# A change to a kernel

A Trainium2 kernel in raw Bass. Each change is traced through the code before it is run; then its result is given, and at the end why.

## The inputs

From the reference program:

~~~python
kernel_name = 'mk_conv_attn_hybrid_d2_conv_nchw256_r2_dcbaa4'
~~~

The reference program's inputs, by name, type and shape:

~~~text
x: float32 [4, 128, 32, 32]
L0_conv_Wq: float32 [16, 128]
L0_conv_bq: float32 [16]
L0_conv_Wk: float32 [16, 128]
L0_conv_bk: float32 [16]
L0_conv_Wv: float32 [128, 128]
L0_conv_bv: float32 [128]
L0_conv_gamma: float32 [1]
L1_attn_qkv_w: float32 [128, 2048]
L1_attn_qkv_b: float32 [2048]
L1_attn_lunchbox: float32 [128, 32]
L1_attn_proj_w: float32 [1024, 128]
L1_attn_proj_b: float32 [128]
L1_ffn_router_w: float32 [8, 128]
L1_ffn_w1: float32 [8, 341, 128]
L1_ffn_w2: float32 [8, 128, 341]
L1_ffn_w3: float32 [8, 341, 128]
~~~

## The kernel

This version passes the check below. Parts that the changes do not touch are left out, as marked.

~~~python
from contextlib import ExitStack
import concourse.bass as bass
from concourse import mybir
ALU = mybir.AluOpType
ACT = mybir.ActivationFunctionType
AX_X = mybir.AxisListType.X
F32 = mybir.dt.float32
F32R = mybir.dt.float32r
BF16 = mybir.dt.bfloat16
I32 = mybir.dt.int32
P = 128
C_IDENT = 0
# ... lines 13 to 16 left out
FFN_MAX = 72
# ... lines 18 to 22 left out
class Uses:
    def __init__(self, filled, drained, order):
        self.filled, self.drained = filled, drained
        self.at = {use: n for n, use in enumerate(order)}
        assert len(self.at) == len(order)
    def before(self, i, use, n=0):
        return self.at[use, i, n] + 1
    def after(self, i, use, n=0):
        return self.at[use, i, n] + 2
    def full(self, i, use, n=0):
        return self.at[use, i, n] + 1
def conv_attn_moe_kernel(nc, x, cst, tri, tokid, pad_ids, wqk, bqk, wvT, bvB, gammaB, wq, bq, lunch, wvD, bvD, wp, bpB,
                         routerT, w13, w2T, out):
    IMAGES, C, N = x.shape
    TILES = N // P
    TOKENS = IMAGES * N
    DQK = 16
    STACK = 4 * DQK
    HEADS = wp.shape[1]
    EXPERTS = routerT.shape[1]
    HID2 = w13.shape[2]
    HID = HID2 // 2
    CHUNK = -(-HID // 3)
# ... lines 46 to 50 left out
    XW = C + 4
# ... lines 52 to 57 left out
    HALF = N // 2
    VCOLS = C + 1
# ... lines 60 to 62 left out
    y_dram = nc.dram_tensor("y_dram", [RESULTS, C], F32, kind="Internal").ap()
    with ExitStack() as ctx:
# ... lines 65 to 68 left out
        def sem(name):
            return ctx.enter_context(nc.semaphore(name))
# ... lines 71 to 73 left out
        wvT_s = sb("wvT_s", [P, C])
        vec_s = sb("vec_s", [P, 2])
# ... lines 76 to 79 left out
        wvD_s = sb("wvD_s", [P, HEADS, C])
        wv_hi = sb("wv_hi", [P, HEADS * C], F32R)
        wv_lo = sb("wv_lo", [P, HEADS * C], F32R)
# ... lines 83 to 85 left out
        bpB_s = sb("bpB_s", [P, C])
# ... lines 87 to 93 left out
        xc = sb("xc", [P, N])
        qk_sum = sb("qk_sum", [P, N])
        qk_hi = sb("qk_hi", [P, N], F32R)
        q_stack = sb("q_stack", [STACK + 2, N], F32R)
        k_stack = sb("k_stack", [STACK + 2, N], F32R)
        gbv = sb("gbv", [P, C])
        v_ext = sb("v_ext", [P, TILES, VCOLS])
        xt = sb("xt", [P, TILES, C])
        row_max2 = sb("row_max2", [P, TILES, 2])
        neg_max = sb("neg_max", [P, TILES])
        neg_max_hi = sb("neg_max_hi", [P, TILES], F32R)
        max_cols = sb("max_cols", [P, TILES, STACK + 2])
        probs = sb("probs", [P, TILES, N])
        rden = sb("rden", [P, TILES])
        t1 = sb("t1", [P, TILES, C])
        stats = sb("stats", [P, TILES, 6])
        mean_var = sb("mean_var", [P, TILES, 2])
        var_eps = sb("var_eps", [P, TILES])
        minus_half = sb("minus_half", [P, TILES])
        rstd = sb("rstd", [P, TILES])
        ln1 = sb("ln1", [P, TILES, C])
        lnT = sb("lnT", [P, N])
# ... lines 116 to 121 stand in the diff
        nbq = sb("nbq", [P, HEADS])
        lunch_sum = sb("lunch_sum", [P, 1])
        qsum = sb("qsum", [P, HEADS])
        g_head = sb("g_head", [P, HEADS])
        g_bv = sb("g_bv", [P, HEADS])
        bp_col = sb("bp_col", [P, 1])
        out_bias = sb("out_bias", [P, HEADS])
        wp_sum = sb("wp_sum", [P, C])
        t2 = sb("t2", [P, IMAGES * TILES, C])
        wp_raw = t2[:, (IMAGES - 1) * TILES:IMAGES * TILES, :]
        ln2_rows = sb("ln2_rows", [P, 2, 2, TILES, XW])
        def ln2x(i):
            return ln2_rows[:, i % 2]
        def ln2(i):
            return ln2_rows[:, i % 2, 0, :, 0:C]
# ... lines 137 to 148 left out
        both = sb("both", [P, TILES, EXPERTS], BF16)
        gates = sb("gates", [P, 2, IMAGES * TILES])
        base = sb("base", [P, EXPERTS])
        tok = sb("tok", [P, 2 * TILES], I32)
# ... lines 153 to 163 left out
        x_hi, x_lo = ([part[:, b * P:(b + 1) * P] for b in range(2)] for part in (lnT_hi, lnT_lo))
        w2_s = [wq_s[0:CHUNK, :].rearrange("p (e c) -> p e c", c=C), wvD_s[0:CHUNK], xc[0:CHUNK, :].rearrange("p (e c) -> p e c", c=C)]
        spare, used = probs[:].rearrange("p m n -> p (m n)"), [0]
# ... lines 167 to 172 left out
        y_rows = [place(C) for _ in range(SLOTS8)]
        spent = v_ext[:].rearrange("p n c -> p (n c)")
        silu1 = [place(HID), spent[:, 0:HID]]
        hidden = [qk_sum[:, k * 3 * CHUNK:(k + 1) * 3 * CHUNK] for k in range(2)]
        hiddenT = [qk_hi[:].bitcast(F32)[:, k * 3 * P:(k + 1) * 3 * P].rearrange("p (k n) -> p k n", n=P) for k in range(2)]
        y_in = probs[:].rearrange("p m n -> p (m n)").rearrange("p (h k n c) -> p h k n c", k=2, n=4, c=C)
        y_out = [place_of[:, 4 * h:4 * h + 4, :].rearrange("p n c -> p (n c)") for place_of in (t1[:], ln1[:], spent[:, 0:TILES * C].rearrange("p (n c) -> p n c", c=C), xt[:]) for h in range(2)]
# ... lines 180 to 193 stand in the diff
                if i < last:
                    order += next_image(i + 1)
                    order += [("turned", i, 0)] * (h == 0)
            if h == 0:
# ... lines 198 to 211 stand in the diff
        Cb = [Uses(sem(f"c_filled{b}"), sem(f"c_drained{b}"), order_c(b)) for b in range(2)]
        def routing(i, h):
            return (A[0], bank_a[0]) if i == IMAGES - 1 else (A[h], bank_a[h])
        def ranking(i):
            return (A[0], bank_a[0]) if i == IMAGES - 1 else (S[0], bank_s[0])
        stack_step, max_step = sem("stack_step"), sem("max_step")
        norm_step, gate_step = sem("norm_step"), sem("gate_step")
        rstd_ready, exp_ready = sem("rstd_ready"), sem("exp_ready")
        ids_added, ln2_copied = sem("ids_added"), sem("ln2_copied")
        xs_stored = [sem(f"xs_stored{i}") for i in range(IMAGES)]
        pads_made, surplus_stored, pads_placed, pads_stored = sem("pads_made"), sem("surplus_stored"), sem("pads_placed"), sem("pads_stored")
        STACK_STEPS, MAX_STEPS, NORM_STEPS, GATE_STEPS = 2, 4, 16, 23
        LN1_STEP, SECOND_STEP, BOTH_STEP, SLOT_STEP = 8, 6, 11, 15
# ... lines 225 to 231 stand in the diff
        gathered = [sem(f"gathered{k}") for k in range(SLOTS8)]
        scattered = [sem(f"scattered{k}") for k in range(SLOTS8)]
        x_turned, x_hi_ready, x_lo_ready = sem("x_turned"), sem("x_hi_ready"), sem("x_lo_ready")
        h13_ready, silu_ready, hidden_ready = sem("h13_ready"), sem("silu_ready"), sem("hidden_ready")
        hidden_turned, hiddenT_ready = sem("hidden_turned"), sem("hiddenT_ready")
        y_ready, y_kept = sem("y_ready"), sem("y_kept")
        y_loaded = [sem(f"y_loaded{h}") for h in range(HALVES)]
        y_added, y_scaled, y_turned = sem("y_added"), sem("y_scaled"), sem("y_turned")
        out_kept, out_stored = sem("out_kept"), sem("out_stored")
        def at_least(eng, s, value):
            if not isinstance(value, int) or value > 0:
                eng.wait_ge(s, value)
        def gathered_value(t, k):
            return t // SLOTS8 * 16 + 16
        scattered_value = gathered_value
        ident = cst_s[:, C_IDENT:C_IDENT + P]
        block = ctx.enter_context(nc.Block())
        @block.sync
# ... lines 250 to 257 stand in the diff
            sp.dma_start(bvB_s[:], bvB).then_inc(loaded["wv"], 16)
            for dst, src in ((wq_s, wq), (bq_s, bq), (lunch_s, lunch), (wvD_s, wvD), (bvD_s, bvD), (wp_raw, wp), (bpB_s, bpB)):
                sp.dma_start(dst if dst is wp_raw else dst[:], src).then_inc(loaded["attn"], 16)
# ... lines 261 to 267 stand in the diff
            sp.dma_start(xs_dram[SURPLUS:SURPLUS + EXPERTS * P, :].rearrange("(e p) c -> p e c", p=P), pads[:]).then_inc(surplus_stored, 16)
            sp.dma_start(w13_raw, w13.rearrange("p e h -> p (e h)")).then_inc(w13_loaded, 16)
            for i in range(2, IMAGES):
                load_x(i)
            last = IMAGES - 1
# ... lines 273 to 279 stand in the diff
            def load_rows(t, row):
                k = t % SLOTS8
                if t >= SLOTS8:
                    sp.wait_ge(scattered[k], scattered_value(t - SLOTS8, k))
                sp.dma_start(x_rows[k], xs_dram[bass.ds(row, P), :]).then_inc(gathered[k], 16)
            for c in Cb:
                sp.wait_ge(c.filled, c.full(last, "pv", K - 1))
            for half, (first, tiles) in enumerate(((0, EARLY_TILES), (EARLY_TILES, LATE_TILES))):
                sp.wait_ge(tables_ready, half + 1)
                if half == 0:
                    sp.wait_ge(surplus_stored, 16)
                    for i in range(last):
                        sp.wait_ge(xs_stored[i], 2 * TILES * 16)
                else:
                    sp.wait_ge(xs_stored[last], 2 * TILES * 16)
                    sp.wait_ge(pads_stored, EXPERTS * 16)
                for j in range(0, tiles, 4):
                    some = min(4, tiles - j)
                    rows = nc.values_load_multi_w_load_instructions(tables[half][1][0:1, j:j + some], engines=[mybir.EngineType.SP],
# ... lines 299 to 301 left out
            for k in range(SLOTS8):
                sp.wait_ge(scattered[k], scattered_value((FFN_TILES - 1 - k) // SLOTS8 * SLOTS8 + k, k))
            for h in range(HALVES):
                for k in range(2):
                    rows = y_dram[k * TOKENS + h * HALF:k * TOKENS + (h + 1) * HALF, :]
                    sp.dma_start(y_in[:, h, k], rows.rearrange("(n p) c -> p n c", p=P)).then_inc(y_loaded[h], 16)
# ... lines 308 to 312 left out
        def _(pe):
            def mm(bank, lhsT, rhs, start=True, stop=True):
                return nc.tensor.matmul(bank, lhsT, rhs, start=start, stop=stop)
# ... lines 316 to 327 left out
            def project_v(i):
                for h in range(2):
                    pe.wait_ge(A[h].drained, A[h].before(i, "v"))
                    for j in range(4):
                        n = 4 * h + j
                        last = mm(bank_a[h][:, j * C:(j + 1) * C], xc[:, n * P:(n + 1) * P], wvT_s[:])
                    last.then_inc(A[h].filled, 1)
            def scores_by_query(i, n):
                if n == 0:
                    pe.wait_ge(stack_step, i * STACK_STEPS + (STACK_STEPS + 1))
                for h in range(2):
                    pe.wait_ge(A[h].drained, A[h].before(i, "scores", n))
                    mm(bank_a[h][:, :], q_stack[0:STACK, n * P:(n + 1) * P],
                       k_stack[0:STACK, h * HALF:(h + 1) * HALF]).then_inc(A[h].filled, 1)
            def max_rows(i):
                pe.wait_ge(max_step, i * MAX_STEPS + MAX_STEPS)
                for h in range(2):
                    pe.wait_ge(A[h].drained, A[h].before(i, "rows"))
                    for j in range(4):
                        last = nc.tensor.transpose(bank_a[h][0:STACK + 2, j * P:(j + 1) * P], max_cols[:, 4 * h + j, :], ident)
                    last.then_inc(A[h].filled, 1)
            def scores_by_key(i, m):
                if m == 0:
                    for h in range(2):
                        pe.wait_ge(A[h].drained, A[h].after(i, "rows"))
                s = S[m % 2]
                pe.wait_ge(s.drained, s.before(i, "scores", m // 2))
                for h in range(2):
                    last = mm(bank_s[m % 2][:, h * HALF:(h + 1) * HALF], k_stack[:, m * P:(m + 1) * P],
                              q_stack[:, h * HALF:(h + 1) * HALF])
                last.then_inc(s.filled, 1)
            def weigh_values(i, n):
# ... lines 360 to 365 stand in the diff
                    last = mm(bank_c[n % 2][:, 0:VCOLS], probs[:, m, n * P:(n + 1) * P], v_ext[:, m, :],
                              start=(m == 0), stop=(m == TILES - 1))
                last.then_inc(c.filled, 1)
            def turn_half(bank, src, h):
                for j in range(4):
                    last = nc.tensor.transpose(bank[:, j * C:(j + 1) * C], src[:, 4 * h + j, :], ident)
                return last
            def turn_ln1(i, h):
                pe.wait_ge(norm_step, i * NORM_STEPS + LN1_STEP // 2 * (h + 1))
                pe.wait_ge(Cb[h].drained, Cb[h].before(i, "ln1"))
                turn_half(bank_c[h], ln1, h).then_inc(Cb[h].filled, 1)
# ... lines 377 to 386 stand in the diff
                for hd in range(HEADS):
                    last = mm(bank_c[0][:, 2 * hd:2 * hd + 2], wq_s[:, hd * P:(hd + 1) * P], ln1_sum[:, :])
                last.then_inc(Cb[0].filled, 1)
            def head_values(i, hd):
                s = S[hd % 2]
# ... lines 392 to 397 stand in the diff
                    for h in range(2):
                        last = mm(bank_s[hd % 2][:, h * HALF:(h + 1) * HALF], w[:, hd * C:(hd + 1) * C], t[:, h * HALF:(h + 1) * HALF],
                                  start=(n == 0), stop=(n == 2))
                last.then_inc(s.filled, 1)
            def biases(i):
                pe.wait_ge(g_step, i * G_STEPS + G_STEPS)
                pe.wait_ge(Cb[1].drained, Cb[1].before(i, "bias"))
                mm(bank_c[1][:, 0:HEADS], wp_sum[:], g_bv[:]).then_inc(Cb[1].filled, 1)
            def project_heads(i, pair, ks):
                h, r = pair // 2, pair % 2
                if ks.start == 0:
                    for s in S:
                        pe.wait_ge(s.drained, s.after(i, "vh", pair))
                    if r == 0:
                        pe.wait_ge(Cb[h].drained, Cb[h].before(i, "attn"))
                dst = bank_c[h][:, r * 2 * P:(r + 1) * 2 * P]
# ... lines 414 to 417 left out
                if r == 1 and ks.stop == HEADS:
                    last.then_inc(Cb[h].filled, 1)
            def turn_out(i, h):
                uses, bank = routing(i, h)
                pe.wait_ge(Cb[h].drained, Cb[h].after(i, "attn"))
                pe.wait_ge(uses.drained, uses.before(i, "turned", h))
# ... lines 424 to 427 left out
            def turn_ln2(i, h):
                uses, bank = routing(i, h)
# ... lines 430 to 432 left out
            def route(i, h):
                uses, bank = routing(i, h)
# ... lines 435 to 441 left out
            def rank(i):
                uses, bank = ranking(i)
# ... lines 444 to 453 left out
            def image(i, first=False, last=False):
# ... lines 455 to 497 left out
                head_values(i, 7)
                if not last:
                    max_rows(i + 1)
                for k in range(HEADS):
                    project_heads(i, 2 + k // 4, range(k % 4 * 2, k % 4 * 2 + 2))
                    if not last:
# ... lines 504 to 525 stand in the diff
            image(IMAGES - 1, last=True)
            final = IMAGES - 1
            def turn_x(t, k):
                if t == 0:
                    pe.wait_ge(A[1].drained, A[1].after(IMAGES - 2, "ln2", 1))
                at_least(pe, x_lo_ready, t)
                pe.wait_ge(gathered[k], gathered_value(t, k))
                nc.tensor.transpose(bank_a[1][:, 0:P], x_rows[k][:, 0:C], ident).then_inc(x_turned, 1)
            def hidden13(t, k, e):
                pe.wait_ge(x_lo_ready, t + 1)
                if t == 0:
                    for s in S:
                        pe.wait_ge(s.drained, s.after(final, "vh", HEADS // 2 - 1))
                at_least(pe, hidden_ready, t - 1)
                hi, lo = x_hi[k % 2], x_lo[k % 2]
                for h, cols in enumerate((slice(0, W_A), slice(W_A, HID2))):
# ... lines 542 to 545 left out
            def turn_hidden(t, k):
                pe.wait_ge(hidden_ready, t + 1)
                if t == 0:
                    pe.wait_ge(Cb[0].drained, Cb[0].after(final, "attn"))
# ... lines 550 to 553 left out
            def result(t, k, e):
# ... lines 555 to 558 left out
                for c in range(3):
                    rows = min(CHUNK, HID - c * CHUNK)
# ... lines 561 to 616 left out
        def _(act):
            def stack_sums(i):
                for h in range(2):
                    act.wait_ge(A[h].filled, A[h].full(i, "qk"))
                    act.wait_ge(stack_step, i * STACK_STEPS + 1)
                    nc.scalar.activation(qk_hi[:, h * HALF:(h + 1) * HALF], bank_a[h][:, :], ACT.Identity, bias=vec_s[:, 0:1])
                    nc.scalar.activation(qk_sum[:, h * HALF:(h + 1) * HALF], bank_a[h][:, :], ACT.Identity,
                                         bias=vec_s[:, 0:1]).then_inc(A[h].drained, 1)
            def keep_xt(i):
                for h in range(2):
                    if not isinstance(i, int) or i > 0:
                        act.wait_ge(Cb[h].drained, Cb[h].after(i - 1, "pv", K - 1))
                    act.wait_ge(A[h].filled, A[h].full(i, "xt"))
                    nc.scalar.copy(xt[:, 4 * h:4 * h + 4, :], bank_a[h][:, :].rearrange("p (n c) -> p n c", c=C)).then_inc(A[h].drained, 1)
            def max_rows(i):
                for h in range(2):
                    act.wait_ge(A[h].filled, A[h].full(i, "rows"))
                    nc.scalar.copy(q_stack[STACK:STACK + 2, h * HALF:(h + 1) * HALF],
                                   bank_a[h][STACK:STACK + 2, :]).then_inc(A[h].drained, 1)
            def exps(i, m):
                s = S[m % 2]
                act.wait_ge(s.filled, s.full(i, "scores", m // 2))
                nc.scalar.activation(probs[:, m, :], bank_s[m % 2][:, :], ACT.Exp, scale=DQK ** -0.5).then_inc(s.drained, 1)
            def split_w13(part):
                act.wait_ge(w13_loaded, 16)
                for c in Cb:
                    act.wait_ge(c.filled, c.full(IMAGES - 1, "pv", K - 1))
# ... lines 644 to 653 stand in the diff
                    nc.scalar.copy(by_stride(lnT_hi, h), bank_c[h][:, :].rearrange("c (p k) -> c p k", k=HEADS)).then_inc(lnT_high, 1)
                for h in range(2):
                    act.wait_ge(lnT_low, 2 * i + h + 1)
                    nc.scalar.activation(lnT[:, h * HALF:(h + 1) * HALF], bank_c[h][:, :], ACT.Identity,
                                         accum_out=ln1_sum[:, h:h + 1]).then_inc(Cb[h].drained, 1)
            def keep_head_values(i):
                act.wait_ge(g_step, i * G_STEPS + 2)
                for hd in range(HEADS):
                    s = S[hd % 2]
                    act.wait_ge(s.filled, s.full(i, "vh", hd // 2))
                    nc.scalar.activation(vh_hi[:, hd % RING, :], bank_s[hd % 2][:, :], ACT.Copy, scale=g_head[:, hd:hd + 1]).then_inc(vh_high, 1)
                    if i == IMAGES - 1 and hd in (1, 4):
                        split_w13(slice(4 * (hd // 4) * HID2, 4 * (hd // 4 + 1) * HID2))
            def keep_ln2T(i, h):
                uses, bank = routing(i, h)
                act.wait_ge(uses.filled, uses.full(i, "ln2", h))
                nc.scalar.copy(lnT[:, h * HALF:(h + 1) * HALF], bank[:, :]).then_inc(uses.drained, 1)
            def copy_ln2(i, h):
                act.wait_ge(norm_step, i * NORM_STEPS + LN2_STEP[h])
                nc.scalar.copy(ln2x(i)[:, 1, 4 * h:4 * h + 4, 0:C], ln2x(i)[:, 0, 4 * h:4 * h + 4, 0:C]).then_inc(ln2_copied, 1)
# ... lines 674 to 677 left out
            def image(i, first=False, last=False):
                if not first:
# ... lines 680 to 683 left out
                    gate_exps(i - 1)
                if not last:
                    stack_sums(i + 1)
                    keep_xt(i + 1)
                keep_ln1T(i)
                keep_head_values(i)
                if not last:
# ... lines 691 to 697 stand in the diff
            for m in range(TILES):
                exps(0, m)
            image(0, first=True)
            for i in range(1, IMAGES - 1):
                image(i)
            image(IMAGES - 1, last=True)
            def silu(t, k):
                act.wait_ge(h13_ready, t + 1)
                at_least(act, hidden_ready, t - 1)
                nc.scalar.activation(silu1[k % 2], bank_s[k % 2][:, H13:H13 + HID], ACT.Silu).then_inc(silu_ready, 1)
            def high_part(t, k):
                act.wait_ge(x_turned, t + 1)
                at_least(act, h13_ready, t - 1)
                nc.scalar.copy(x_hi[k % 2], bank_a[1][:, 0:P]).then_inc(x_hi_ready, 1)
            def keep_y(t, k):
# ... lines 713 to 715 left out
                nc.scalar.copy(y_rows[k], bank_c[1][:, 0:C]).then_inc(y_kept, 1)
# ... lines 717 to 743 left out
        def _(dve):
            V = nc.vector
            def step(ins, s, start, n):
                ins.then_inc(s, 1)
                dve.wait_ge(s, start + n)
            def bcast_e(ap):
                return ap.unsqueeze(2).broadcast_to([P, TILES, EXPERTS])
            def make_stacks(i):
                for h in range(2):
                    dve.wait_ge(A[h].drained, A[h].after(i, "qk"))
                for k, (dst, lo) in enumerate(((q_stack, 0), (k_stack, STACK))):
                    rows = slice(lo, lo + STACK)
                    V.scalar_tensor_tensor(out=dst[0:STACK, :], in0=qk_hi[rows, :].bitcast(F32), scalar=cst_s[rows, C_LOW:C_LOW + 1],
                                           in1=qk_sum[rows, :], op0=ALU.mult, op1=ALU.add).then_inc(stack_step, 1)
            def keep_v(i):
                for h in range(2):
                    dve.wait_ge(A[h].filled, A[h].full(i, "v"))
                    V.scalar_tensor_tensor(out=v_ext[:, 4 * h:4 * h + 4, 0:C], in0=bank_a[h][:, :].rearrange("p (n c) -> p n c", c=C),
                                           scalar=vec_s[:, 1:2], in1=gbv[:].unsqueeze(1).broadcast_to([P, 4, C]),
                                           op0=ALU.mult, op1=ALU.add).then_inc(A[h].drained, 1)
            def row_max(i, n):
                for h in range(2):
                    dve.wait_ge(A[h].filled, A[h].full(i, "scores", n))
                    V.reduce_max(row_max2[:, n, h:h + 1], bank_a[h][:, :], AX_X).then_inc(A[h].drained, 1)
# ... lines 768 to 775 stand in the diff
            def attended(i, n):
                c = Cb[n % 2]
                dve.wait_ge(c.filled, c.full(i, "pv", n // 2))
                s0 = (i * TILES) + n
                V.reciprocal(rden[:, n:n + 1], bank_c[n % 2][:, C:VCOLS]).then_inc(den_ready, 1)
                dve.wait_ge(den_ready, s0 + 1)
                V.scalar_tensor_tensor(out=t1[:, n, :], in0=bank_c[n % 2][:, 0:C], scalar=rden[:, n:n + 1],
                                       in1=xt[:, n, :], op0=ALU.mult, op1=ALU.add).then_inc(c.drained, 1)
            def norm_vars(i, tiles, first, eps):
                dve.wait_ge(norm_step, i * NORM_STEPS + (first + 1))
                for n in range(tiles.start, tiles.stop):
                    last = V.bn_aggr(mean_var[:, n, :], stats[:, n, :])
                step(last, norm_step, i * NORM_STEPS, first + 2)
                V.tensor_scalar(var_eps[:, tiles], mean_var[:, tiles, 1], eps, None, ALU.add).then_inc(norm_step, 1)
# ... lines 790 to 794 left out
            def t1_stats(i, n):
                c = Cb[n % 2]
                dve.wait_ge(c.drained, c.after(i, "pv", n // 2))
# ... lines 798 to 800 left out
            def head_weights(i):
                s0 = i * G_STEPS
# ... lines 803 to 827 left out
            def linear_attended(i, h):
                uses, bank = routing(i, h)
# ... lines 830 to 887 left out
            def keep_ranks(i):
                uses, bank = ranking(i)
# ... lines 890 to 902 left out
            def split_w13(k):
                part = slice(4 * k * HID2, 4 * (k + 1) * HID2)
# ... lines 905 to 916 left out
            def tile_table(half, n_words, start_of):
                words, rows = tables[half]
                T = n_words * SLOTS8
# ... lines 920 to 952 left out
            def late_table():
                tile_table(1, LATE_WORDS, lambda: V.tensor_tensor(offset[:, 0:EXPERTS], taken[:], ends[:], ALU.subtract))
            def place_pads():
                dve.wait_ge(A[0].drained, A[0].after(IMAGES - 1, "rank"))
                V.tensor_scalar(pad_slots[:], base[:], cst_s[:, C_ROW:C_ROW + 1], None, ALU.add).then_inc(pads_placed, 1)
            def image(i, first=False, last=False):
                half_a, half_b, t1_tile = slice(0, 4), slice(4, 8), lambda n: t1[:, n, :]
                for n in range(TILES):
                    attended(i, n)
                    if n >= 1:
                        t1_stats(i, n - 1)
                    if n == 0 and not first:
                        linear_attended(i - 1, 1)
                    if n == 1 and not first:
                        norm2(i - 1, 1)
# ... lines 968 to 974 stand in the diff
                        pick_first(i - 1)
                t1_stats(i, TILES - 1)
                norm_vars(i, half_b, 4, 1e-5)
                if not first:
                    pick_second(i - 1)
                normalise(i, t1_tile, ln1, half_b, 1)
                if not first:
                    keep_ranks(i - 1)
                low_lnT(i)
                if not last:
                    make_stacks(i + 1)
                head_weights(i)
                if not last:
                    keep_v(i + 1)
# ... lines 989 to 1020 left out
                if not first and not last:
                    set_gates(i - 1)
                keep_outT(i, 1)
                norm2(i, 0)
                if last:
                    V.memset(hidden[0][:, HID:3 * CHUNK], 0.0)
                    V.memset(hidden[1][:, HID:3 * CHUNK], 0.0).then_inc(hidden_cleared, 1)
            V.memset(max_cols[:], 0.0).then_inc(consts_made, 1)
            V.memset(v_ext[:, :, C:VCOLS], 1.0).then_inc(consts_made, 1)
            V.memset(k_stack[STACK:STACK + 2, :].bitcast(F32), 1.0).then_inc(consts_made, 1)
# ... lines 1031 to 1047 stand in the diff
            dve.wait_ge(loaded["tok"], 16)
            V.tensor_scalar(nbq[:], bq_s[:], float(N), None, ALU.mult).then_inc(heads_made, 1)
            V.tensor_reduce(lunch_sum[:], lunch_s[:], AX_X, ALU.add).then_inc(setup, 1)
            V.tensor_copy(base[:], regions[:, 0:EXPERTS]).then_inc(setup, 1)
            dve.wait_ge(setup, 3)
            V.tensor_scalar(lunch_sum[:], lunch_sum[:], float(max(P, lunch.shape[1])) ** -0.5, None, ALU.mult).then_inc(heads_made, 1)
            V.tensor_reduce(wp_sum[:], wp_raw.rearrange("p k c -> p c k"), AX_X, ALU.add).then_inc(heads_made, 1)
# ... lines 1055 to 1063 stand in the diff
            image(IMAGES - 1, last=True)
            last = IMAGES - 1
            def low_part(t, k):
                dve.wait_ge(x_hi_ready, t + 1)
                V.tensor_tensor(x_lo[k % 2], bank_a[1][:, 0:P], x_hi[k % 2].bitcast(F32), ALU.subtract).then_inc(x_lo_ready, 1)
            def multiply(t, k):
                dve.wait_ge(silu_ready, t + 1)
                at_least(dve, hidden_turned, t - 1)
                V.tensor_tensor(hidden[k % 2][:, 0:HID], silu1[k % 2], bank_s[k % 2][:, H13 + HID:H13 + HID2], ALU.mult).then_inc(hidden_ready, 1)
            def keep_hiddenT(t, k):
                dve.wait_ge(hidden_turned, t + 1)
                at_least(dve, y_ready, t - 1)
                V.tensor_copy(hiddenT[k % 2][0:CHUNK], bank_c[0][0:CHUNK, 0:3 * P].rearrange("p (k n) -> p k n", n=P)).then_inc(hiddenT_ready, 1)
# ... lines 1077 to 1126 left out
        def _(pool):
            G = nc.gpsimd
# ... lines 1129 to 1144 left out
            def image(i):
# ... lines 1146 to 1152 left out
                for hd in range(HEADS):
                    pool.wait_ge(vh_high, i * HEADS + hd + 1)
                    if i == IMAGES - 1:
                        scatter_rows(i - 1, range(2 * hd, 2 * hd + 2))
                    elif i >= 1:
                        scatter_rows(i - 1, range(hd, hd + 1))
                rstds(i, 2)
                if 1 <= i < IMAGES - 1:
                    for m in range(1, TILES, 2):
                        pool.wait_ge(S[1].drained, S[1].after(i + 1, "scores", m // 2))
                        k = HEADS + m // 2
                        scatter_rows(i - 1, range(k, k + 1))
                if i < IMAGES - 1:
                    rstds(i, 3)
            last = IMAGES - 1
            G.memset(pads[:], 0.0).then_inc(pool_made, 1)
            pool.wait_ge(loaded["cst"], 32)
            G.tensor_scalar(pad_id[:], cst_s[:, C_TILE:C_TILE + EXPERTS], float(P), cst_s[:, C_ROW:C_ROW + 1], ALU.mult, ALU.add).then_inc(pool_made, 1)
            pool.wait_ge(pool_made, 3)
            G.tensor_scalar(pads[:, :, C].bitcast(I32), pad_id[:], float(2 * TOKENS + EXPERTS * P), None, ALU.add).then_inc(pads_made, 1)
# ... lines 1173 to 1178 stand in the diff
                pool.wait_ge(y_kept, t + 1)
                G.indirect_dma_start(y_dram, bass.IndirectOffsetOnAxis(ap=x_rows[k][:, C:C + 1].bitcast(I32), axis=0), y_rows[k], None).then_inc(scattered[k], 16)
            for t in range(FFN_TILES):
                if t == 0:
                    rstds(last, 3)
                scatter(t, t % SLOTS8)
                if 10 <= t < 26:
# ... lines 1186 to 1190 left out
def host_layout(np, ml, d):
# ... lines 1192 to 1200 left out
    ident = np.eye(P, dtype=np.float32)
# ... lines 1202 to 1207 left out
    tok = np.arange(2)[:, None, None] * tokens + np.arange(tiles)[None, :, None] * P + np.arange(P)[None, None, :]
    tok = tok.reshape(2 * tiles, P).T.astype(np.int32)
    cst = np.concatenate([ident, low, np.tile(experts - e, (P, 1)), np.tile(e * tokens, (P, 1)), np.tile(np.arange(FFN_MAX), (P, 1)),
                          np.arange(P)[:, None], np.tile(float(experts) ** (np.arange(FFN_MAX) % 8), (P, 1)),
                          np.tile(np.arange(P), (P, 1)), np.tile(tok[0] // P + (images - 1) * n // P, (P, 1))], 1).astype(np.float32)
    rows = np.arange(P)
# ... lines 1214 to 1218 left out
    w2 = np.transpose(f["L1_ffn_w2"], (2, 0, 1))
# ... lines 1220 to 1254 left out
~~~

## The check

Each version is built for the chip and then run in the instruction-level simulator with its race detector on. The run must end, and the outputs must be finite and agree with the reference within bounds. A version can fail by a data race, a semaphore race, a deadlock, NaN or inf, wrong values, a read of memory that it has not written, or a refusal by the build. The simulator fills memory that was never written with NaN and refuses most reads of bytes that still belong to an earlier tile.

## Change 1, to the kernel above

~~~diff
--- before.py
+++ after.py
@@ -116,6 +116,7 @@
         lnT_hi = sb("lnT_hi", [P, N], F32R)
         lnT_lo = sb("lnT_lo", [P, N], F32R)
         outT = lnT
+        wv_raw = ln1[:].rearrange("p n c -> p (n c)")
         def by_stride(half, h):
             return half[:].rearrange("c (k p) -> c p k", k=HEADS)[:, h * (P // 2):(h + 1) * (P // 2), :]
         ln1_sum = sb("ln1_sum", [P, 2])
@@ -180,14 +181,15 @@
         bank_a = [psum(f"bank_a{h}", [P, 512]) for h in range(2)]
         bank_s = [psum(f"bank_s{h}", [P, N]) for h in range(2)]
         bank_c = [psum(f"bank_c{h}", [P, 512]) for h in range(2)]
-        loaded = {n: sem(f"{n}_loaded") for n in ("cst", "wqk", "wv", "attn", "router", "w2", "tok")}
+        loaded = {n: sem(f"{n}_loaded") for n in ("cst", "wqk", "vec", "wv", "attn", "router", "w2", "tok")}
         x_loaded, w13_loaded, w13_parts = sem("x_loaded"), sem("w13_loaded"), sem("w13_parts")
         consts_made, pool_made = sem("consts_made"), sem("pool_made")
         K = TILES // 2
         def order_a(h):
             def next_image(i):
                 return [("qk", i, 0), ("xt", i, 0), ("v", i, 0)] + [("scores", i, n) for n in range(TILES)] + [("rows", i, 0)]
-            order, last = next_image(0), IMAGES - 1
+            first = [("qk", 0, 0), ("xt", 0, 0), ("wv", 0, 0)] + [("bp", 0, 0)] * (h == 0) + [("rows", 0, 0)]
+            order, last = first, IMAGES - 1
             for i in range(IMAGES):
                 if i > 0:
                     order += [("turned", i - 1, 1)] * (h == 1) + [("ln2", i - 1, h)] + [("route", i - 1, 0)] * (h == 0)
@@ -198,14 +200,14 @@
                 order += [("turned", last, 0), ("turned", last, 1), ("ln2", last, 0), ("ln2", last, 1), ("route", last, 0), ("rank", last, 0)]
             return order
         def order_s(b):
-            order = [("scores", 0, m) for m in range(K)]
+            order = [("first", 0, k) for k in range(K)] + [("scores", 0, m) for m in range(K)]
             for i in range(IMAGES):
                 order += [("rank", i - 1, 0)] * (i > 0 and b == 0) + [("vh", i, k) for k in range(HEADS // 2)]
                 if i + 1 < IMAGES:
                     order += [("scores", i + 1, m) for m in range(K)]
             return order
         def order_c(b):
-            return [use for i in range(IMAGES) for use in [("pv", i, k) for k in range(K)]
+            return [("v", 0, 0)] + [use for i in range(IMAGES) for use in [("pv", i, k) for k in range(K)]
                     + [("ln1", i, 0), ("qsum" if b == 0 else "bias", i, 0), ("attn", i, 0)]]
         A = [Uses(sem(f"a_filled{h}"), sem(f"a_drained{h}"), order_a(h)) for h in range(2)]
         S = [Uses(sem(f"s_filled{b}"), sem(f"s_drained{b}"), order_s(b)) for b in range(2)]
@@ -225,7 +227,8 @@
         LN2_STEP = (12, 16)
         setup, den_ready, tok_step = sem("setup"), sem("den_ready"), sem("tok_step")
         heads_made, vh_high, lnT_high, lnT_low = sem("heads_made"), sem("vh_high"), sem("lnT_high"), sem("lnT_low")
-        wv_turned, wv_high, g_step, bias_ready = sem("wv_turned"), sem("wv_high"), sem("g_step"), sem("bias_ready")
+        qk_high, qk_added, wv_low = sem("qk_high"), sem("qk_added"), sem("wv_low")
+        wv_high, g_step, bias_ready = sem("wv_high"), sem("g_step"), sem("bias_ready")
         G_STEPS = 3
         tables_ready, table_step, hidden_cleared = sem("tables_ready"), sem("table_step"), sem("hidden_cleared")
         w13_low = sem("w13_low")
@@ -250,8 +253,8 @@
         def _(sp):
             sp.dma_start(xc[:], x[0]).then_inc(x_loaded, 16)
             sp.dma_start(wqk_s[:], wqk).then_inc(loaded["wqk"], 16)
-            sp.dma_start(vec_s[:, 0:1], bqk).then_inc(loaded["wqk"], 16)
-            sp.dma_start(vec_s[:, 1:2], gammaB).then_inc(loaded["wqk"], 16)
+            sp.dma_start(vec_s[:, 0:1], bqk).then_inc(loaded["vec"], 16)
+            sp.dma_start(vec_s[:, 1:2], gammaB).then_inc(loaded["vec"], 16)
             sp.dma_start(cst_s[:], cst).then_inc(loaded["cst"], 16)
             sp.dma_start(tri_s[:], tri).then_inc(loaded["cst"], 16)
             sp.dma_start(wvT_s[:], wvT).then_inc(loaded["wv"], 16)
@@ -261,7 +264,8 @@
             sp.dma_start(routerT_s[:], routerT).then_inc(loaded["router"], 16)
             sp.dma_start(tok[:], tokid).then_inc(loaded["tok"], 16)
             def load_x(i):
-                sp.wait_ge(A[1].filled, A[1].full(i - 1, "v"))
+                bank = (Cb if i == 1 else A)[1]
+                sp.wait_ge(bank.filled, bank.full(i - 1, "v"))
                 sp.dma_start(xc[:], x[bass.ds(i, 1)].rearrange("i c n -> c (i n)")).then_inc(x_loaded, 16)
             load_x(1)
             sp.wait_ge(pads_made, 1)
@@ -273,7 +277,6 @@
             sp.wait_ge(A[1].filled, A[1].full(last, "v"))
             sp.dma_start(w2_s[2], w2T[:, 2]).then_inc(loaded["w2"], 16)
             sp.wait_ge(wv_high, 3)
-            sp.wait_ge(heads_made, 7)
             sp.dma_start(w2_s[1], w2T[:, 1]).then_inc(loaded["w2"], 16)
             sp.wait_ge(Cb[0].filled, Cb[0].full(last, "qsum"))
             sp.dma_start(w2_s[0], w2T[:, 0]).then_inc(loaded["w2"], 16)
@@ -360,6 +363,8 @@
                 if n == 0:
                     for s in S:
                         pe.wait_ge(s.drained, s.after(i, "scores", TILES // 2 - 1))
+                if i == 0 and n < 2:
+                    return
                 c = Cb[n % 2]
                 pe.wait_ge(c.drained, c.before(i, "pv", n // 2))
                 for m in range(TILES):
@@ -377,10 +382,12 @@
             def turn_wv():
                 pe.wait_ge(loaded["attn"], 16 * 7)
                 for h in range(2):
+                    pe.wait_ge(A[h].drained, A[h].before(0, "wv"))
                     for j in range(4):
-                        last = nc.tensor.transpose(bank_c[h][:, j * C:(j + 1) * C], wvD_s[:, 4 * h + j, :], ident)
-                    last.then_inc(wv_turned, 1)
-                nc.tensor.transpose(bank_s[0][:, 0:P], bpB_s[:], ident).then_inc(wv_turned, 1)
+                        last = nc.tensor.transpose(bank_a[h][:, j * C:(j + 1) * C], wvD_s[:, 4 * h + j, :], ident)
+                    last.then_inc(A[h].filled, 1)
+                pe.wait_ge(A[0].drained, A[0].before(0, "bp"))
+                nc.tensor.transpose(bank_a[0][:, 0:P], bpB_s[:], ident).then_inc(A[0].filled, 1)
             def head_sums(i):
                 for h in range(2):
                     pe.wait_ge(Cb[h].drained, Cb[h].after(i, "ln1"))
@@ -392,6 +399,10 @@
                 pe.wait_ge(s.drained, s.before(i, "vh", hd // 2))
                 if hd == 0:
                     pe.wait_ge(lnT_high, 2 * i + 2)
+                if hd == 0 and i == 0:
+                    pe.wait_ge(heads_made, 5)
+                    pe.wait_ge(wv_high, 3)
+                    pe.wait_ge(wv_low, 1)
                 for n, (w, t) in enumerate(((wv_hi, lnT_hi), (wv_lo, lnT_hi), (wv_hi, lnT_lo))):
                     if hd == 0 and n == 2:
                         pe.wait_ge(lnT_low, 2 * i + 2)
@@ -504,22 +515,49 @@
                         scores_by_key(i + 1, k)
                     if k == 1:
                         turn_out(i, 0)
-            pe.wait_ge(loaded["wqk"], 48)
+            def project_first_v():
+                for h in range(2):
+                    pe.wait_ge(Cb[h].drained, Cb[h].before(0, "v"))
+                    for j in range(4):
+                        n = 4 * h + j
+                        last = mm(bank_c[h][:, j * C:(j + 1) * C], xc[:, n * P:(n + 1) * P], wvT_s[:])
+                    last.then_inc(Cb[h].filled, 1)
+            def first_scores_by_query(n):
+                if n == 0:
+                    pe.wait_ge(stack_step, 1 + STACK_STEPS)
+                s = S[n % 2]
+                pe.wait_ge(s.drained, s.before(0, "first", n // 2))
+                for h in range(2):
+                    last = mm(bank_s[n % 2][:, h * HALF:(h + 1) * HALF], q_stack[0:STACK, n * P:(n + 1) * P],
+                              k_stack[0:STACK, h * HALF:(h + 1) * HALF])
+                last.then_inc(s.filled, 1)
+            def weigh_first_values(m):
+                pe.wait_ge(S[m % 2].drained, S[m % 2].after(0, "scores", m // 2))
+                for n in range(2):
+                    if m == 0:
+                        pe.wait_ge(Cb[n].drained, Cb[n].before(0, "pv", 0))
+                    last = mm(bank_c[n][:, 0:VCOLS], probs[:, m, n * P:(n + 1) * P], v_ext[:, m, :], start=(m == 0), stop=(m == TILES - 1))
+                    if m == TILES - 1:
+                        last.then_inc(Cb[n].filled, 1)
+            pe.wait_ge(loaded["wqk"], 16)
             project_qk(0)
             pe.wait_ge(loaded["cst"], 32)
+            pe.wait_ge(qk_high, 2)
             project_xt(0)
             pe.wait_ge(loaded["wv"], 32)
-            project_v(0)
-            pe.wait_ge(consts_made, 4)
+            project_first_v()
+            turn_wv()
+            pe.wait_ge(consts_made, 5)
             for n in range(TILES):
-                scores_by_query(0, n)
-            turn_wv()
+                first_scores_by_query(n)
             max_rows(0)
-            pe.wait_ge(wv_high, 3)
+            for m in range(2):
+                scores_by_key(0, m)
             for m in range(TILES):
-                scores_by_key(0, m)
+                if m + 2 < TILES:
+                    scores_by_key(0, m + 2)
+                weigh_first_values(m)
             pe.wait_ge(loaded["router"], 16)
-            pe.wait_ge(heads_made, 7)
             image(0, first=True)
             for i in range(1, IMAGES - 1):
                 image(i)
@@ -644,10 +682,21 @@
                 nc.scalar.copy(w13_hi[:, part], w13_raw[:, part]).then_inc(w13_parts, 1)
             def keep_wv():
                 for h in range(2):
-                    act.wait_ge(wv_turned, h + 1)
-                    nc.scalar.copy(wv_hi[:, h * HALF:(h + 1) * HALF], bank_c[h][:, :]).then_inc(wv_high, 1)
-                act.wait_ge(wv_turned, 3)
-                nc.scalar.copy(bp_col[:], bank_s[0][:, 0:1]).then_inc(wv_high, 1)
+                    part = slice(h * HALF, (h + 1) * HALF)
+                    act.wait_ge(A[h].filled, A[h].full(0, "wv"))
+                    nc.scalar.copy(wv_hi[:, part], bank_a[h][:, :])
+                    nc.scalar.copy(wv_raw[:, part], bank_a[h][:, :]).then_inc(A[h].drained, 1)
+                    act.wait_ge(A[h].drained, A[h].after(0, "wv"))
+                    act.sem_inc(wv_high, 1)
+                act.wait_ge(A[0].filled, A[0].full(0, "bp"))
+                nc.scalar.copy(bp_col[:], bank_a[0][:, 0:1]).then_inc(A[0].drained, 1)
+                act.wait_ge(A[0].drained, A[0].after(0, "bp"))
+                act.sem_inc(wv_high, 1)
+            def first_high():
+                act.wait_ge(loaded["vec"], 32)
+                for h in range(2):
+                    act.wait_ge(A[h].filled, A[h].full(0, "qk"))
+                    nc.scalar.activation(qk_hi[:, h * HALF:(h + 1) * HALF], bank_a[h][:, :], ACT.Identity, bias=vec_s[:, 0:1]).then_inc(qk_high, 1)
             def keep_ln1T(i):
                 for h in range(2):
                     act.wait_ge(Cb[h].filled, Cb[h].full(i, "ln1"))
@@ -691,7 +740,7 @@
                     max_rows(i + 1)
                     for m in range(TILES):
                         exps(i + 1, m)
-            stack_sums(0)
+            first_high()
             keep_xt(0)
             keep_wv()
             max_rows(0)
@@ -768,8 +817,12 @@
             def negate_max(i):
                 s0 = i * MAX_STEPS
                 for h in range(2):
-                    dve.wait_ge(A[h].drained, A[h].after(i, "scores", TILES - 1))
-                step(V.tensor_reduce(neg_max[:], row_max2[:], AX_X, ALU.max, negate=True), max_step, s0, 1)
+                    if i == 0:
+                        dve.wait_ge(S[h].drained, S[h].after(0, "first", K - 1))
+                    else:
+                        dve.wait_ge(A[h].drained, A[h].after(i, "scores", TILES - 1))
+                maxima = row_max2[:, :, 0:1] if i == 0 else row_max2[:]
+                step(V.tensor_reduce(neg_max[:], maxima, AX_X, ALU.max, negate=True), max_step, s0, 1)
                 step(V.tensor_copy(neg_max_hi[:], neg_max[:]), max_step, s0, 2)
                 V.tensor_copy(max_cols[:, :, STACK], neg_max_hi[:].bitcast(F32)).then_inc(max_step, 1)
                 V.tensor_tensor(max_cols[:, :, STACK + 1], neg_max[:], neg_max_hi[:].bitcast(F32), ALU.subtract).then_inc(max_step, 1)
@@ -968,7 +1021,9 @@
                     if n == 4:
                         norm_vars(i, half_a, 0, 1e-5)
                     if n == 5:
-                        if not first:
+                        if first:
+                            dve.wait_ge(wv_low, 1)
+                        else:
                             shift_logits(i - 1)
                         normalise(i, t1_tile, ln1, half_a, 0)
                     if n == 6 and not first:
@@ -1031,17 +1086,33 @@
             for bank in (*A, *S, *Cb):
                 dve.sem_inc(bank.drained, 1)
             dve.sem_inc(stack_step, 1)
-            dve.wait_ge(loaded["wqk"], 48)
+            V.memset(ln2_rows[:], 0.0).then_inc(consts_made, 1)
+            def first_sums():
+                dve.wait_ge(loaded["vec"], 32)
+                for h in range(2):
+                    dve.wait_ge(A[h].filled, A[h].full(0, "qk"))
+                    V.tensor_scalar(qk_sum[:, h * HALF:(h + 1) * HALF], bank_a[h][:, :], vec_s[:, 0:1], None, ALU.add).then_inc(A[h].drained, 1)
+            def first_row_max(n):
+                s = S[n % 2]
+                dve.wait_ge(s.filled, s.full(0, "first", n // 2))
+                V.reduce_max(row_max2[:, n, 0:1], bank_s[n % 2][:, :], AX_X).then_inc(s.drained, 1)
+            def keep_first_v():
+                for h in range(2):
+                    dve.wait_ge(Cb[h].filled, Cb[h].full(0, "v"))
+                    V.scalar_tensor_tensor(out=v_ext[:, 4 * h:4 * h + 4, 0:C], in0=bank_c[h][:, :].rearrange("p (n c) -> p n c", c=C),
+                                           scalar=vec_s[:, 1:2], in1=gbv[:].unsqueeze(1).broadcast_to([P, 4, C]),
+                                           op0=ALU.mult, op1=ALU.add).then_inc(Cb[h].drained, 1)
+            first_sums()
             dve.wait_ge(loaded["cst"], 32)
+            dve.wait_ge(qk_high, 2)
+            make_stacks(0)
             dve.wait_ge(loaded["wv"], 32)
             V.tensor_scalar(gbv[:], bvB_s[:], vec_s[:, 1:2], None, ALU.mult).then_inc(consts_made, 1)
-            dve.wait_ge(consts_made, 4)
-            make_stacks(0)
-            keep_v(0)
+            dve.wait_ge(consts_made, 5)
             for n in range(TILES):
-                row_max(0, n)
+                first_row_max(n)
             negate_max(0)
-            V.memset(ln2_rows[:], 0.0).then_inc(consts_made, 1)
+            keep_first_v()
             V.tensor_scalar(regions[:], cst_s[:, C_TILE:C_TILE + EXPERTS + 1], float(REGION), None, ALU.mult).then_inc(setup, 1)
             dve.wait_ge(setup, 1)
             dve.wait_ge(loaded["attn"], 16 * 7)
@@ -1055,9 +1126,6 @@
             V.tensor_copy(wp_hi[:], wp_raw).then_inc(heads_made, 1)
             dve.wait_ge(heads_made, 4)
             V.tensor_tensor(wp_lo[:], wp_raw, wp_hi[:].bitcast(F32), ALU.subtract).then_inc(heads_made, 1)
-            dve.wait_ge(wv_high, 3)
-            for h in range(2):
-                V.tensor_tensor(wv_lo[:, h * HALF:(h + 1) * HALF], bank_c[h][:, :], wv_hi[:, h * HALF:(h + 1) * HALF].bitcast(F32), ALU.subtract).then_inc(heads_made, 1)
             image(0, first=True)
             for i in range(1, IMAGES - 1):
                 image(i)
@@ -1173,6 +1241,8 @@
             pool.wait_ge(surplus_stored, 16)
             G.tensor_scalar(pads[:, :, C].bitcast(I32), pad_id[:], float(2 * TOKENS), None, ALU.add).then_inc(pool_made, 1)
             pool.wait_ge(pool_made, 4)
+            pool.wait_ge(wv_high, 2)
+            G.tensor_tensor(wv_lo[:], wv_raw, wv_hi[:].bitcast(F32), ALU.subtract).then_inc(wv_low, 1)
             for i in range(IMAGES):
                 image(i)
             def scatter(t, k):
~~~

### Trace

1. Inventory, in the diff's order.
- `wv_raw`: a view of `ln1`, 1024 fp32 columns.
- Semaphores: `vec` split from `wqk`; `qk_high`, `qk_added`, `wv_low` added; `wv_turned` removed.
- Orders: A gains `wv`, `bp` and loses image 0's `v` and `scores`; S gains `first`; Cb gains `("v", 0, 0)`.
- SP: bqk and gammaB count on `vec`; `load_x(1)` waits on Cb[1]; `heads_made, 7` removed.
- PE: `weigh_values` returns early for i=0, n<2; `turn_wv` moves to bank_a; `head_values` gains three waits; first-image routines and a new prologue.
- ACT: `keep_wv` copies twice; `first_high` replaces `stack_sums(0)`.
- DVE: `negate_max`, a `wv_low` wait, the `ln2_rows` memset moved, `first_sums`, `first_row_max`, `keep_first_v`; the wv_lo subtracts removed.
- Pool: the wv_lo subtract.

2. A counts. A[0]: qk 0, xt 1, wv 2, bp 3, rows 4. A[1]: qk 0, xt 1, wv 2, rows 3. Each drained starts at 1 through `dve.sem_inc(bank.drained, 1)`. DVE drains qk (2), ACT drains xt (3), wv (4) and, on A[0], bp (5). `before(0, "bp")` is 4 and `before(0, "rows")` is 5 on A[0], 4 on A[1]. These agree, and PE issues in the listed order.

3. S counts. `first` occupies 0..3 per bank, image 0's scores 4..7. After four `first_row_max` drains each S stands at 5, which is `before(0, "scores", 0)`. `negate_max(0)` waits `after(0, "first", 3)` = 5. Does the interleaved loop block? At m=0 `scores_by_key(0, 2)` needs drained 6, given by `exps(0, 0)`; at m=5 `scores_by_key(0, 7)` needs 8 on S[1], given by `exps(0, 5)`; m=6 and m=7 only weigh. ACT's exps need only the scores, so there is no cycle.

4. Cb counts. `v` is 0, so `full` is 1 and `before(0, "pv", 0)` is 2, reached by `keep_first_v`. At m=0 both Cb waits occur, and Cb[1]'s covers the v_ext tiles 4 to 7 used at m=4..7. The pv groups for n=0 and n=1 stay open together, but in different banks, so neither start flag clears the other. `weigh_values(0, 2)` then asks `before(0, "pv", 1)` = 3, which `attended(0, 0)` supplies.

5. May `load_x(1)` overwrite `xc` early? It waits Cb[1].filled at 1, on the last projection of `project_first_v`. qk and xt products were issued earlier on PE, and the Trainium skill says matmuls complete in program order. Closed.

6. `consts_made`: max_cols, v_ext ones, k_stack ones, ln2_rows, gbv: five. PE and DVE wait for 5, and DVE's gbv increment precedes its own wait. `heads_made` is now nbq, lunch_sum, wp_sum, wp_hi, wp_lo: five, matching PE's wait. Whether a left-out line still asks 7 is not visible.

7. `stack_step`: 1 at the start, then two from `make_stacks(0)`: 3. PE waits 3 in `first_scores_by_query(0)`, and ACT's `stack_sums(1)` also waits 3. `make_stacks(0)` waits both qk drains and `qk_high` 2, so qk_sum and qk_hi are complete.

8. `row_max2[:, :, 1]` is unwritten for image 0. `maxima = row_max2[:, :, 0:1] if i == 0` avoids it. The reduce yields [P, 8]. Closed.

9. Weights. ACT writes `wv_hi` and `wv_raw`; the increment is on the second copy, and ACT waits for that drain before `act.sem_inc(wv_high, 1)`. ACT is strict FIFO. Pool waits `wv_high` 2, both halves, and writes `wv_lo` from SBUF only, legal for Pool. PE waits `wv_low` 1 before the first head. DVE waits `wv_low` 1 before its first `ln1` write at n=5, so the alias is ordered. Could Pool's own waits cycle? Its surplus store needs `load_x(1)` on SP, which needs only Cb[1]'s v; no.

10. SP overwrites wvD_s after `wv_high` 3: PE's transposes were finished before ACT's copies could start. For `bp_col`, DVE no longer waits `wv_high`; but its `attended(0, 0)` waits for pv, which waits on ACT's exps, which follow ACT's own wait for the bp drain. Ordered.

11. bank_a during qk. Before, one engine read it: `stack_sums` had both activations on ACT. Now ACT runs
`act.wait_ge(A[h].filled, A[h].full(0, "qk"))`, then `activation(qk_hi..., bank_a[h][:, :]...)`, while DVE runs
`dve.wait_ge(A[h].filled, A[h].full(0, "qk"))`, then `V.tensor_scalar(qk_sum..., bank_a[h][:, :]...)`.
Both also wait `loaded["vec"], 32`. For h=0 both are released at A[0].filled = 1. Does anything order them? DVE's `qk_high` wait stands after `first_sums()`, so it orders make_stacks only. ACT waits on nothing from DVE before `keep_xt(0)`. `qk_added` is created but no printed line increments or waits on it.

12. Are two reads harmless? The data would be the same, and PE waits `qk_high` 2 and the A drain before xt overwrites, so no write races. The Trainium skill's PSUM page however says two engines on one bank × quadrant at once collide, reads against reads included, with wrong data for the readers. Both reads take all 128 partitions and 512 columns of one bank, over the same interval. h=1 has the same pair.

13. Other ACT/DVE bank accesses that the change brings: `keep_wv` is ACT alone on bank_a, `keep_first_v` DVE alone on bank_c, `first_row_max` DVE alone on bank_s with exps behind the drains through PE. Only the qk pair is open.

14. Weighing. Counts, aliases and first writes close. The one open fault is the unordered ACT and DVE access to bank_a[0], then bank_a[1], at the start of the kernel, released by one semaphore value. It should be met first as a PSUM bank conflict. The doubt is whether the detector counts a pair of reads; if it does not, the printed lines point to a pass. Left-out waits on `heads_made` are the smaller doubt.

Verdict before the run: it fails with a data race (chance of passing: 35 in 100).

### Result

The version failed with a data race.

~~~text
PsumBankConflict: PSUM bank conflict (core 0): Activation READ(bank_a0) and the earlier DVE READ(bank_a0) both use PSUM bank 0, partitions 0-31, and nothing orders them: the earlier instruction is DVE instruction #5 and engine Activation is only synchronized with DVE instructions through #0.
Prior Instruction I-7652 : DVE TensorScalarPtr wait:S[a_filled0]>=1 out=[dt.float32@qk_sum_sb_set:[[1024, 128], [1, 512]]] in=[dt.float32@bank_a0_set:[[512, 128], [1, 512]], dt.float32@vec_s_sb_set:[[2, 128], [1, 1]]] op0=AluOpType.add reverse0=False op1=AluOpType.bypass reverse1=False apply_transpose=False is_tensor_scalar_addr=False is_scalar_tensor_tensor=False is_tensor_tensor_scan=False negate_second_output=False  update:S[a_drained0]++1
Current Instruction I-6675 : ACT Activation wait:S[a_filled0]>=1 out=[dt.float32r@qk_hi_sb_set:[[1024, 128], [1, 512]]] in=[dt.float32@bank_a0_set:[[512, 128], [1, 512]], dt.float32@vec_s_sb_set:[[2, 128], [1, 1]], 1, 0] func=ActivationFunctionType.Identity  update:S[qk_high]++1
~~~

## Trying a fix

Step 11 found it: DVE's `qk_sum` read and ACT's `qk_hi` read of `bank_a0` both wait only for `a_filled0` at 1, and ACT has seen DVE through #0, not #5. Each half needs an order, `bank_a1` included; ACT's existing `qk_high` increments can give it.

~~~diff
--- before.py
+++ after.py
@@ -1092,4 +1092,5 @@
                 for h in range(2):
                     dve.wait_ge(A[h].filled, A[h].full(0, "qk"))
+                    dve.wait_ge(qk_high, h + 1)
                     V.tensor_scalar(qk_sum[:, h * HALF:(h + 1) * HALF], bank_a[h][:, :], vec_s[:, 0:1], None, ALU.add).then_inc(A[h].drained, 1)
             def first_row_max(n):
~~~

With the patch, DVE reads `bank_a[h]` only after ACT's activation on that half has raised `qk_high` to `h + 1`. Both increments come from ACT in order, so the wait for 1 is safe, and ACT waits on nothing from DVE before them, so no cycle arises. The drain counts stay unchanged. The remaining risk is a fault that this one hid, likely a left-out wait on `heads_made` or `consts_made`. Chance of passing: 80 in 100.

The patched version passed the check.

The run confirms that ordering the two reads of each half clears the report; the patched version was not run on a chip. The patch cures the fault and gives up the overlap of both reads on one half. Its `bank_a1` part was not tested alone. "Both wait only" is false: `loaded["vec"], 32` is awaited too. DVE's later `dve.wait_ge(qk_high, 2)` is now redundant, and no printed line uses `qk_added`.

## Why change 1 failed

The Trainium skill's PSUM page gives the rule: two engines on one bank × quadrant must be ordered, reads against reads included. Before the change, ACT alone did both reads in `stack_sums`, so no second engine met it there. The fault matters on a chip if the reads overlap: the page measured `PSUM_COLLISION` and mostly wrong data for ScalarE-read with VectorE-read. This kernel on a chip: not run.

The trace in hindsight. The trace's forecast of a data race was right. Step 11 decided it by seeing that `qk_high` is awaited after DVE's read; step 12 added the read-read rule. The counts of steps 3, 4 and 6 hold when recounted.

Step 6 left open a hidden wait for `heads_made` 7. The patch does not touch `heads_made` and the patched run ended, so no left-out wait on it stays unmet. Step 14's doubt whether reads count is settled by the message. Step 12's "the A drain before xt overwrites" rests on the left-out body of `project_xt`.

To carry over. When two different engines among TensorE, ScalarE and VectorE access the same 32-partition quadrant of one PSUM bank, check that semaphores order the two accesses, even if both only read; a shared wait on the producer does not order them.
